# A change to a kernel

A Trainium2 kernel in raw Bass. Each change is traced through the code before it is run; then its result is given, and at the end why.

## The inputs

The reference program's inputs, by name, type and shape:

~~~text
x: float32 [32, 32, 128]
ctx_1024: float32 [32, 257, 128]
mask_BxSxS2_ik0: int32 [32, 32, 257]
mask_Bx1x1xS2_ik0: int32 [32, 1, 1, 257]
L0_xattn_Wq: float32 [128, 128]
L0_xattn_bq: float32 [128]
L0_xattn_Wk: float32 [128, 128]
L0_xattn_bk: float32 [128]
L0_xattn_Wv: float32 [128, 128]
L0_xattn_bv: float32 [128]
L0_xattn_Wo: float32 [128, 128]
L0_xattn_bo: float32 [128]
L0_attn_w_qkv: float32 [128, 384]
L0_attn_b_qkv: float32 [384]
L0_attn_w_proj: float32 [128, 128]
L0_attn_b_proj: float32 [128]
L0_ffn_ln_g: float32 [128]
L0_ffn_ln_b: float32 [128]
L0_ffn_abel_w: float32 [128, 128]
L0_ffn_abel_b: float32 [128]
L0_ffn_gate_w_moe: float32 [128, 8]
L0_ffn_gate_b_moe: float32 [8]
L0_ffn_w1: float32 [8, 128, 512]
L0_ffn_b1: float32 [8, 512]
L0_ffn_w2: float32 [8, 512, 128]
L0_ffn_b2: float32 [8, 128]
L0_ffn_gens: float32 [3, 128, 128]
L0_ffn_mix_w: float32 [256, 1]
L0_ffn_mix_b: float32 [1]
L1_xattn_Wq: float32 [128, 128]
L1_xattn_bq: float32 [128]
L1_xattn_Wk: float32 [128, 128]
L1_xattn_bk: float32 [128]
L1_xattn_Wv: float32 [128, 128]
L1_xattn_bv: float32 [128]
L1_xattn_Wo: float32 [128, 128]
L1_xattn_bo: float32 [128]
L1_attn_qK: float32 [128, 128]
L1_attn_qV: float32 [128, 128]
L1_attn_kK: float32 [128, 128]
L1_attn_kV: float32 [128, 128]
L1_attn_vK: float32 [128, 128]
L1_attn_vV: float32 [128, 128]
L1_attn_pK: float32 [128, 128]
L1_attn_pV: float32 [128, 128]
L1_attn_fK: float32 [512, 128]
L1_attn_fV: float32 [512, 128]
L1_ffn_router_w: float32 [8, 128]
L1_ffn_router_b: float32 [8]
L1_ffn_W: float32 [8, 128, 256]
L1_ffn_V: float32 [8, 128, 256]
L1_ffn_W_out: float32 [8, 256, 128]
~~~

## The kernel

This version passes the check below. Parts that the changes do not touch are left out, as marked.

~~~python
import concourse.bass as bass
from concourse import mybir
from contextlib import ExitStack
NB, NQ, NK, D = 32, 32, 257, 128
TOKENS = NB * NQ
P = 128
TILES = TOKENS // P
BPT = P // NQ
GROUPS = 2
TPG = TILES // GROUPS
GW = TPG * P
H, HD = 16, D // 16
HG = 4
HPG = H // HG
KC = NK // P
LAST = KC * P
NE, DF, DH = 8, 4 * D, 256
# ... lines 18 to 21 left out
def perceiver(nc, io, out_d):
# ... lines 23 to 25 left out
    with ctx:
        def sb(name, shape, dt=fp32):
            return ctx.enter_context(nc.sbuf_tensor(name, shape, dt))
# ... lines 29 to 42 left out
                           ("inv_rows", GROUPS), ("oT", GROUPS), ("k_p", GROUPS), ("kT", GROUPS))})
        in_stages.update({
            "q_p": {st: GROUPS for st in "bcef"}, "qT": {st: GROUPS for st in "bcef"},
# ... lines 46 to 52 stand in the diff
        in_stages.update({f"{w}_loaded{slot}": {"d": 16 * NE // 2, "g": n * 16 * NE // 2} for w, n in (("w1", 2), ("w2", 1)) for slot in range(2)})
        def stage_of(name):
            stage, _, rest = name.partition("_")
            return (stage, rest) if rest in in_stages and stage in in_stages[rest] else (None, name)
        def sem(name):
            name = stage_of(name)[1]
            if name not in sems:
                sems[name] = ctx.enter_context(nc.semaphore(name))
            return sems[name]
        def nth(name, n):
            stage, rest = stage_of(name)
            if stage is not None:
                stages = list(in_stages[rest])
                n = n + sum(in_stages[rest][st] for st in stages[:stages.index(stage)])
            return sem(name), n
        x = sb("x", [P, TILES, D])
        res = sb("res", [P, TILES, D])
        h = sb("h", [P, TILES, D])
        hT = sb("hT", [P, TOKENS])
# ... lines 72 to 82 left out
        ident = sb("ident", [P, P])
# ... lines 84 to 91 left out
        mean_var = sb("mean_var", [P, TILES, 2])
        var_eps = sb("var_eps", [P, 2, TILES])
        rstd = sb("rstd", [P, 2, TILES])
# ... lines 95 to 102 left out
        cols = sb("cols", [P, 16])
# ... lines 104 to 111 left out
        head_inv = sb("head_inv", [P, GROUPS, HG, TPG * HPG])
        taylor = sb("taylor", [P, 3, D])
        gen = sb("gen", [P, 3, D])
# ... lines 115 to 126 stand in the diff
        b1_rows = sb("b1_rows", [NE * 4, D])
        b1_cols = sb("b1_cols", [P, NE * 4])
        b1_now = sb("b1_now", [P, 2, 4])
        b2_rows = sb("b2_rows", [NE, D])
        w1 = sb("w1", [P, 2, DF])
        w2 = sb("w2", [P, 2, 4, D])
        iota_i = sb("iota_i", [P, NE], i32)
        iota8 = sb("iota8", [P, NE])
        logits = sb("logits", [P, TILES, NE])
# ... lines 136 to 138 left out
        top_p = sb("top_p", [P, 3, TILES])
        pick = sb("pick", [P, 2, TILES, NE])
        w_token = sb("w_token", [P, NE, TILES])
        w_tokenT = sb("w_tokenT", [NE, TOKENS])
# ... lines 143 to 156 left out
        f_sum = sb("f_sum", [P, 5, TILES])
        f_inv = sb("f_inv", [P, 5, TILES])
        routerT = sb("routerT", [P, NE])
# ... lines 160 to 166 stand in the diff
            return t[:, g * TPG:(g + 1) * TPG, :] if len(t.shape) == 3 else t[:, g * GW:(g + 1) * GW]
        def first_batches(t):
            return isinstance(t, int) and t == 0
        def later(step, t, slot, b, n):
            t, slot = (t, slot) if b + n < BPT else (t + 1, 1 - slot)
            if not (isinstance(t, int) and t == TILES):
# ... lines 173 to 177 left out
        def over_batches(eng, step):
            def pair(t0):
# ... lines 180 to 191 left out
        def link(eng, key, ins):
            eng.wait_ge(sem("step_" + key), mark(key, ins))
# ... lines 194 to 228 left out
        before = r1[:, G0:G0 + P]
# ... lines 230 to 240 left out
        abel = oT[:, :].rearrange("p (t d) -> p t d", t=TILES)
        moe = kT[:, :].rearrange("p (t d) -> p t d", t=TILES)
        moeT = aT
# ... lines 244 to 249 stand in the diff
            at = 2 * TOKENS + (2 * slot + part) * DF
            return parts[:, at:at + DF]
        def split_product(out, slot, cols_, g):
# ... lines 253 to 261 left out
        def _(sp):
            sp.dma_start(x[:, :, :], io["x"].rearrange("(t b) q d -> (b q) t d", t=TILES)).then_inc(sem("x_loaded"), 16)
            sp.dma_start(gen[:, :, :], io["L0_ffn_gens"].rearrange("i p n -> p i n")).then_inc(sem("gen_loaded"), 16)
            for i, name in enumerate(("L0_xattn_Wq", "L0_xattn_Wv", "L0_xattn_Wo", "L1_attn_pK")):
                sp.dma_start(w_a[:, i, :], io[name]).then_inc(sem("w_a_loaded"), 16)
            sp.dma_start(wk0[:, :], io["L0_xattn_Wk"]).then_inc(sem("b_w_loaded"), 16)
            for c, name in ((BQ0, "L0_xattn_bq"), (BV0, "L0_xattn_bv"), (BK0, "L0_xattn_bk")):
                sp.dma_start(cols[:, c:c + 1], io[name].rearrange("(p a) -> p a", a=1)).then_inc(sem("b_w_loaded"), 16)
            sp.dma_start(bo_row[:, :], io["L0_xattn_bo"].rearrange("(a n) -> a n", a=1).broadcast_to([P, D])).then_inc(sem("b_w_loaded"), 16)
            sp.dma_start(ctx_last[:, :], io["ctx_1024"][:, LAST, :]).then_inc(sem("ctx_last_loaded"), 16)
            for b in range(0, NB, 8):
                for c in range(KC):
                    sp.dma_start(ctx_keys[:, b:b + 8, c, :], io["ctx_1024"][b:b + 8, c * P:(c + 1) * P, :].rearrange("b k d -> k b d")).then_inc(sem(f"ctx_loaded{b // 8}"), 16)
            mask_i = r4[:, 0:TILES * NK].bitcast(i32).rearrange("p (t k) -> p t k", t=TILES)
            sp.dma_start(mask_i, io["mask_BxSxS2_ik0"].rearrange("(t b) q k -> (b q) t k", t=TILES)).then_inc(sem("mask0_loaded"), 16)
            sp.dma_start(w_qkv[:, :], io["L0_attn_w_qkv"]).then_inc(sem("c_w_loaded"), 16)
            sp.dma_start(w_proj[:, :], io["L0_attn_w_proj"]).then_inc(sem("c_w_loaded"), 16)
            for i, c in enumerate((BQ, BK, BV)):
                sp.dma_start(cols[:, c:c + 1], io["L0_attn_b_qkv"][i * D:(i + 1) * D].rearrange("(p a) -> p a", a=1)).then_inc(sem("c_w_loaded"), 16)
            sp.dma_start(bproj_row[:, :], io["L0_attn_b_proj"].rearrange("(a n) -> a n", a=1).broadcast_to([P, D])).then_inc(sem("c_w_loaded"), 16)
            for name, dst, src in (
                ("d", abel_w[:, :], io["L0_ffn_abel_w"]), ("d", gate_w[:, :], io["L0_ffn_gate_w_moe"]),
                ("d", cols[:, LN_G:LN_G + 1], io["L0_ffn_ln_g"].rearrange("(p a) -> p a", a=1)),
# ... lines 285 to 291 stand in the diff
            ):
                sp.dma_start(dst, src).then_inc(sem("d_w_loaded"), 16)
            for i, name in enumerate(("Wq", "Wk", "Wv", "Wo")):
                sp.dma_start(w_e[:, i, :], io["L1_xattn_" + name]).then_inc(sem("e_w_loaded"), 16)
            for c, name in ((BQ1, "bq"), (BK1, "bk"), (BV1, "bv")):
                sp.dma_start(cols[:, c:c + 1], io["L1_xattn_" + name].rearrange("(p a) -> p a", a=1)).then_inc(sem("e_w_loaded"), 16)
            sp.dma_start(bo1_row[:, :], io["L1_xattn_bo"].rearrange("(a n) -> a n", a=1).broadcast_to([P, D])).then_inc(sem("e_w_loaded"), 16)
            for i, name in enumerate(("qK", "kK", "vK")):
                sp.dma_start(w_b[:, i, :], io["L1_attn_" + name]).then_inc(sem("f_w_loaded"), 16)
            sp.dma_start(router_row[:, :], io["L1_ffn_router_b"].rearrange("(a n) -> a n", a=1).broadcast_to([P, NE])).then_inc(sem("g_w_loaded"), 16)
            sp.wait_ge(sem("b_av"), TILES)
            sp.dma_start(router_rows[:, :], io["L1_ffn_router_w"]).then_inc(sem("g_w_loaded"), 16)
            for i, name in enumerate(("qV", "kV", "vV", "pV")):
                sp.dma_start(w_v[:, i, :], io["L1_attn_" + name]).then_inc(sem("f_w_loaded"), 16)
            sp.dma_start(f_k, io["L1_attn_fK"].rearrange("(i p) d -> p i d", i=4)).then_inc(sem("f_w_loaded"), 16)
            sp.dma_start(f_v, io["L1_attn_fV"].rearrange("(i p) d -> p i d", i=4)).then_inc(sem("f_w_loaded"), 16)
            def load_expert(e, slot):
                sp.dma_start(w1[:, slot, :], w1_d(e)).then_inc(sem(f"d_w1_loaded{slot}"), 16)
                sp.dma_start(w2[:, slot, :, :], w2_d(e)).then_inc(sem(f"d_w2_loaded{slot}"), 16)
# ... lines 311 to 319 left out
            def load_mask(t, slot):
                src = io["mask_Bx1x1xS2_ik0"].rearrange("b a c k -> (a c) (b k)")[:, bass.ds(t * BPT * NK, BPT * NK)]
# ... lines 322 to 351 left out
        def pool_rstd(gp, ph, g, n):
            gp.wait_ge(*nth(ph + "_var", g + 1))
            sl = slice(g * TPG, (g + 1) * TPG)
            mh = minus_half[:, 0:n * TPG].rearrange("p (n t) -> p n t", n=n)
            nc.gpsimd.tensor_tensor(rstd[:, 0:n, sl], var_eps[:, 0:n, sl], mh, ALU.pow).then_inc(sem(ph + "_rstd"), 1)
# ... lines 357 to 360 left out
        def dve_k_heads(v, ph, g):
            v.wait_ge(*nth(ph + "_kT", g + 1))
            for j in range(TPG):
                src = kT[:, g * GW + j * P:g * GW + (j + 1) * P].rearrange("p (b k) -> p b k", b=BPT)
# ... lines 365 to 376 left out
        def pool_inv_tok(gp, ph, g):
            gp.wait_ge(*nth(ph + "_inv", g + 1))
            for j in range(TPG):
                dst = h[:, g * TPG + j, :].rearrange("p (a h d) -> p a h d", a=HG, h=HPG)
                i = nc.gpsimd.tensor_copy(dst, head_inv[:, g, :, j * HPG:(j + 1) * HPG].unsqueeze(3).broadcast_to([P, HG, HPG, HD]))
            i.then_inc(sem(ph + "_inv_tok"), 1)
# ... lines 383 to 396 left out
        def _(gp):
# ... lines 398 to 421 left out
            for g in range(GROUPS):
                pool_rstd(gp, "b", g, 1)
# ... lines 424 to 426 left out
            link(gp, "g", nc.gpsimd.memset(before[:, :], 1.0))
            nc.gpsimd.affine_select(out=before[:, :], in_=before[:, :], compare_op=ALU.is_ge, fill=0.0, base=-1,
                                    pattern=[[1, P]], channel_multiplier=-1).then_inc(sem("g_before"), 1)
            for g in range(GROUPS):
# ... lines 431 to 444 stand in the diff
                gp.wait_ge(sem("d_abel"), g + 1)
                nc.gpsimd.tensor_tensor(gx(x, g), gx(x, g), gx(abel, g), ALU.add).then_inc(sem("d_x_abel"), 1)
# ... lines 447 to 457 left out
            def prepare_queries(t, slot, b):
                nc.gpsimd.tensor_tensor(e_q[:, b, :].rearrange("p (g h q) -> p g h q", g=HG, h=HPG),
                                        qT[:, bass.ds(t * P + b * NQ, NQ)].unsqueeze(1).unsqueeze(1).broadcast_to([P, HG, HPG, NQ]),
                                        blk[:, :, :].unsqueeze(3).broadcast_to([P, HG, HPG, NQ]), ALU.mult).then_inc(sem("e_q"), 1)
# ... lines 462 to 489 left out
            for g in range(GROUPS):
                gp.wait_ge(sem("f_x2"), g + 1)
                nc.gpsimd.tensor_tensor(gx(x, g), gx(x, g), gx(res, g), ALU.add).then_inc(sem("f_x_res"), 1)
# ... lines 493 to 495 left out
        def dve_layer_norm(v, ph, g, src, twice=False):
            t0 = g * TPG
            for j in range(t0, t0 + TPG):
                i = nc.vector.bn_stats(stats[:, j, :], src[:, j, :])
            link(v, "v", i)
            for j in range(t0, t0 + TPG):
                i = nc.vector.bn_aggr(mean_var[:, j, :], stats[:, j, :])
            link(v, "v", i)
            var = mean_var[:, t0:t0 + TPG, 1:2].rearrange("p t a -> p (t a)")
            i = nc.vector.tensor_scalar(var_eps[:, 0, t0:t0 + TPG], var, EPS, None, ALU.add)
# ... lines 506 to 519 stand in the diff
            for j in range(TPG):
                i = nc.tensor.transpose(group_bank(g, k)[:, j * P:(j + 1) * P], src[:, g * TPG + j, :], ident[:, :])
            return i
# ... lines 523 to 608 left out
        def dve_split_x(v, ph):
            for g in range(GROUPS):
                high, low = gx(x_part(0), g), gx(x_part(1), g)
                v.wait_ge(*nth(ph + "_hT", g + 1))
                nc.vector.tensor_copy(high.bitcast(fp32r), gx(hT, g)).then_inc(sem(ph + "_x_high"), 1)
                v.wait_ge(*nth(ph + "_x_high", g + 1))
                nc.vector.tensor_tensor(low.bitcast(fp32r), gx(hT, g), high, ALU.subtract).then_inc(sem(ph + "_x_split"), 1)
        def dve_top2(v, ph):
# ... lines 617 to 621 left out
            nc.vector.tensor_tensor(top_p[:, 0, :], top8[:, :, 1:2].rearrange("p t a -> p (t a)"), top8[:, :, 0:1].rearrange("p t a -> p (t a)"),
                                    ALU.subtract).then_inc(sem(ph + "_top_diff"), 1)
            v.wait_ge(*nth(ph + "_top_diff", 1))
            link(v, "v", nc.vector.tensor_copy(top_f[:, :, :], top_index[:, :, 0:2]))
            for k in range(2):
                i = nc.vector.tensor_tensor(pick[:, k, :, :], iota8[:, :].unsqueeze(1).broadcast_to([P, TILES, NE]),
                                            top_f[:, :, k:k + 1].broadcast_to([P, TILES, NE]), ALU.is_equal)
            if ph == "g":
                link(v, "v", i)
                nc.vector.tensor_tensor(picked[:, :, :], pick[:, 0, :, :], pick[:, 1, :, :], ALU.add).then_inc(sem("g_picked_before"), 1)
# ... lines 632 to 646 stand in the diff
                    t = g * TPG + j
                    i = nc.vector.scalar_tensor_tensor(moe[:, t, :], bank[4 + g][:, j * P:(j + 1) * P],
                                                       w_token[:, :, :].rearrange("p e t -> p (e t)")[:, bass.ds(e * TILES + t, 1)],
                                                       moe[:, t, :], ALU.mult, ALU.add)
                i.then_inc(sem(ph + "_acc"), 1)
        @block.tensor
        def _(pe):
# ... lines 654 to 664 left out
                    i.then_inc(sem("taylor_p"), 1)
# ... lines 666 to 705 left out
            pe.wait_ge(sem("taylorT"), 1)
# ... lines 707 to 742 left out
            for g in range(GROUPS):
                pe_transpose_group(pe, g, h, 0, [("c_h", g + 1)]).then_inc(sem("c_hT_p"), 1)
            for g in range(GROUPS):
                pe.wait_ge(*nth("c_hT", g + 1))
                nc.tensor.matmul(group_bank(g, 1)[:, :], w_qkv[:, D:2 * D], gx(hT, g), start=True, stop=True).then_inc(sem("c_k_p"), 1)
                nc.tensor.matmul(group_bank(g, 2)[:, :], w_qkv[:, 0:D], gx(hT, g), start=True, stop=True).then_inc(sem("c_q_p"), 1)
# ... lines 749 to 751 left out
            for g in range(GROUPS):
                pe.wait_ge(*nth("c_obT", g + 1))
                for j in range(TPG):
# ... lines 755 to 761 stand in the diff
            for g in range(GROUPS):
                pe.wait_ge(*nth("d_hT", g + 1))
                for j in range(TPG):
                    t = g * TPG + j
                    i = nc.tensor.matmul(bank[7][:, t * NE:(t + 1) * NE], hT[:, t * P:(t + 1) * P], gate_w[:, :], start=True, stop=True)
            i.then_inc(sem("d_logits"), 1)
            def up(e, slot, first):
# ... lines 769 to 771 left out
                for n in range(8):
                    if not (first and n < 4):
# ... lines 774 to 793 stand in the diff
                for i_ in range(3):
# ... lines 795 to 843 stand in the diff
                pe.wait_ge(sem("e_v"), BPT * t + (b + 1))
                nc.tensor.matmul(bank[4][:, 0:NK], w_e[:, 1, :], ctxT[:, bass.ds(BPT * t + b, 1), :].rearrange("p a k -> p (a k)"),
# ... lines 846 to 852 left out
                i.then_inc(sem("e_v_p"), 1)
# ... lines 854 to 1031 left out
        def _(a_):
            def out_of_bank(dst, src, wait, done, bias=None, scale=None):
                a_.wait_ge(*nth(wait[0], wait[1]))
                if bias is None and scale is None:
                    i = nc.scalar.activation(dst, src, ACT.Copy)
                else:
                    i = nc.scalar.activation(dst, src, ACT.Identity, bias=bias if bias is not None else 0.0,
                                             scale=scale if scale is not None else 1.0)
                i.then_inc(sem(done), 1)
# ... lines 1041 to 1053 left out
            for t in range(TILES):
                a_.wait_ge(*nth("b_max", t + 1))
                nc.scalar.activation(b_probs(t), b_probs(t), ACT.Exp, bias=row_max[:, TILES + t:TILES + t + 1], scale=D ** -0.5,
                                     accum_out=row_sum[:, t:t + 1]).then_inc(sem("b_exp"), 1)
            for t in range(TILES):
                a_.wait_ge(sem("b_lastT"), t + 1)
                out_of_bank(b_probsT(t), bank[t][:, 0:LAST], ("b_pT", t + 1), "b_probsT")
            for t in range(TILES):
                a_.wait_ge(*nth("b_inv", t + 1))
# ... lines 1063 to 1067 left out
            a_.wait_ge(sem("c_w_loaded"), 16 * 6)
            for g in range(GROUPS):
                out_of_bank(gx(hT, g), group_bank(g, 0)[:, :], ("c_hT_p", g + 1), "c_hT")
            for g in range(GROUPS):
                out_of_bank(gx(kT, g), group_bank(g, 1)[:, :], ("c_k_p", g + 1), "c_kT", bias=cols[:, BK:BK + 1])
                out_of_bank(gx(qT, g), group_bank(g, 2)[:, :], ("c_q_p", g + 1), "c_qT", bias=cols[:, BQ:BQ + 1])
            act_self_attention(a_, "c", hT, "c_hT")
# ... lines 1075 to 1081 stand in the diff
            def gelu(e, slot):
                nc.scalar.activation(b1_now[:, slot, :], b1_cols[:, bass.ds(4 * e, 4)], ACT.Copy).then_inc(sem("b1_now"), 1)
                a_.wait_ge(sem("b1_now"), e + 1)
                for n in range(8):
                    c, g = n // GROUPS, n % GROUPS
                    a_.wait_ge(*nth("d_up", 8 * e + (n + 1)))
                    nc.scalar.activation(hidden(slot)[:, c, g * GW:(g + 1) * GW], bank[n % 4][:, :], ACT.Gelu,
# ... lines 1089 to 1099 stand in the diff
            with a_.Fori(1, NE // 2) as pair_of_experts:
                e = 2 * pair_of_experts
                gelu(e, 0)
                a_.wait_ge(sem("taylorT_p"), pair_of_experts + 1)
# ... lines 1104 to 1112 stand in the diff
            def exps(t, slot, b):
                a_.wait_ge(sem("e_masked"), BPT * t + (b + 1))
                for g in range(HG):
                    n = b * HG + g
                    i = nc.scalar.activation(e_probs[b][:, g, :], e_probs[b][:, g, :], ACT.Exp, bias=e_nmax[:, n:n + 1], scale=HD ** -0.5,
                                             accum_out=e_sum[:, n:n + 1])
                i.then_inc(sem("e_exp"), 1)
            def act_step(t, slot, b):
                later(values_out, t, slot, b, 2)
                a_.wait_ge(sem("e_p_last_p"), BPT * t + (b + 1))
                nc.scalar.activation(e_p_lastT[:, b % 2, :], bank[7][0:BPT * HG, 2 * P:3 * P], ACT.Copy).then_inc(sem("e_p_lastT"), 1)
                a_.wait_ge(sem("e_pT0"), BPT * t + (b + 1))
# ... lines 1125 to 1141 left out
            for g in range(GROUPS):
                a_.wait_ge(*nth("f3_max", g + 1))
                for j in range(TPG):
                    t = g * TPG + j
                    for k in range(3):
                        i = nc.scalar.activation(patterns(g)[:, j, k, :], group_bank(g, j)[:, k * D:(k + 1) * D], ACT.Exp,
                                                 bias=f_nmax[:, k, t:t + 1], scale=D ** -0.5, accum_out=f_sum[:, k, t:t + 1])
# ... lines 1149 to 1156 left out
            for g in range(GROUPS):
                a_.wait_ge(*nth("fp_max", g + 1))
                for j in range(TPG):
                    t = g * TPG + j
                    i = nc.scalar.activation(p_probs(g)[:, j, :], group_bank(g, 2)[:, j * D:(j + 1) * D], ACT.Exp,
                                             bias=f_nmax[:, 3, t:t + 1], scale=D ** -0.5, accum_out=f_sum[:, 3, t:t + 1])
# ... lines 1163 to 1165 left out
            for g in range(GROUPS):
                out_of_bank(gx(hT, g), group_bank(g, 1)[:, :], ("f2_hT_p", g + 1), "f2_hT")
            for g in range(GROUPS):
                for j in range(TPG):
                    t = g * TPG + j
                    a_.wait_ge(*nth("ff_max", t + 1))
                    nc.scalar.activation(f_probs(g)[:, j, :, :].rearrange("p c n -> p (c n)"), group_bank(g, j)[:, :], ACT.Exp,
                                         bias=f_nmax[:, 4, t:t + 1], scale=D ** -0.5, accum_out=f_sum[:, 4, t:t + 1]).then_inc(sem("ff_exp"), 1)
# ... lines 1174 to 1184 stand in the diff
                    a_.wait_ge(*nth("g_up", 8 * pair_of_experts + (k + 1)))
                    nc.scalar.activation(silu_b(n), bank[2 * (n % 2) + 1][:, :], ACT.Silu).then_inc(sem("g_silu"), 1)
        @block.vector
        def _(v):
            eye3 = ident[:, :].unsqueeze(1).broadcast_to([P, 3, D])
            bank3 = bank[4][:, 0:3 * P].rearrange("p (i n) -> p i n", i=3)
            def dve_expm_step(n):
                if n == 0:
                    v.wait_ge(sem("gen_loaded"), 16)
                    nc.vector.scalar_tensor_tensor(taylor[:, :, :], gen[:, :, :], 1.0 / (ORDER << SQUARINGS), eye3, ALU.mult, ALU.add).then_inc(sem("taylor"), 1)
                elif n < ORDER:
                    v.wait_ge(sem("taylor_p"), n)
                    nc.vector.scalar_tensor_tensor(taylor[:, :, :], bank3, 1.0 / ((ORDER - n) << SQUARINGS), eye3, ALU.mult, ALU.add).then_inc(sem("taylor"), 1)
# ... lines 1198 to 1237 left out
            for t in range(TILES):
                v.wait_ge(*nth("b_exp", t + 1))
                nc.vector.tensor_scalar(b_last[:, t, :], last_mask[:, t, :], b_probs(t)[:, LAST:NK], None, ALU.mult).then_inc(sem("b_last"), 1)
                nc.vector.reciprocal(row_inv[:, t:t + 1], row_sum[:, t:t + 1]).then_inc(sem("b_inv"), 1)
# ... lines 1242 to 1250 left out
            for g in range(GROUPS):
                dve_normalise(v, "c", g, x)
            dve_self_attention(v, "c", False)
            for g in range(GROUPS):
                v.wait_ge(*nth("c_x_bias", g + 1))
                v.wait_ge(*nth("c_projected", g + 1))
                nc.vector.tensor_tensor(gx(x, g), gx(x, g), group_bank(g, 2)[:, :].rearrange("p (j n) -> p j n", j=TPG), ALU.add).then_inc(sem("c_x"), 1)
            v.wait_ge(*nth("c_x", GROUPS))
# ... lines 1259 to 1267 stand in the diff
            dve_top2(v, "d")
            by_expert = w_token[:, :, :].rearrange("p e t -> p t e")
# ... lines 1270 to 1286 stand in the diff
                v.wait_ge(sem("taylorT_p"), pair_of_experts + 1)
                nc.vector.tensor_copy(taylor[:, :, :], bank[6][:, 0:3 * P].rearrange("p (i n) -> p i n", i=3)).then_inc(sem("taylor"), 1)
                dve_accumulate(v, "d", e - 1)
# ... lines 1290 to 1318 stand in the diff
                dve_normalise(v, "e", g, x)
            def keys_out(t, slot, b):
                v.wait_ge(sem("e_prep"), BPT * t + (b + 1))
                v.wait_ge(sem("e_k_p"), BPT * t + (b + 1))
                nc.vector.scalar_tensor_tensor(e_k[:, b, :], bank[4][:, 0:NK], cols[:, BK1:BK1 + 1], e_keep[:, b, :], ALU.add, ALU.mult).then_inc(sem("e_k"), 1)
                nc.vector.tensor_scalar(e_add[:, b, :], e_keep[:, b, :], 1.0, 10000.0 * HD ** 0.5, ALU.subtract, ALU.mult).then_inc(sem("e_add"), 1)
            def last_values_out(t, slot, b):
                if b == 0:
                    v.wait_ge(sem("e_v_last_p"), t + 1)
                    nc.vector.tensor_tensor(e_v_last[:, slot, :].rearrange("p (g f) -> p g f", g=HG),
                                            bank[7][0:BPT * HG, 3 * P:4 * P].rearrange("p (g f) -> p g f", g=HG),
                                            e_group[:, :].unsqueeze(2).broadcast_to([BPT * HG, HG, NQ]), ALU.mult).then_inc(sem("e_v_last"), 1)
# ... lines 1331 to 1341 left out
            def dve_step(t, slot, b):
# ... lines 1343 to 1353 left out
                nc.vector.tensor_tensor(e_scaled[:, 1, :, :], bank[7][:, 0:P].rearrange("p (h q) -> p h q", h=HPG), e_scaled[:, 0, :, :],
                                        ALU.mult).then_inc(sem("e_scaled"), 1)
                v.wait_ge(sem("e_scaled"), BPT * t + (b + 1))
                nc.vector.tensor_reduce(oT[:, bass.ds(t * P + b * NQ, NQ)], e_scaled[:, 1, :, :].rearrange("p h q -> p q h"),
                                        AX, ALU.add).then_inc(sem("e_done"), 1)
# ... lines 1359 to 1363 left out
            for g in range(GROUPS):
                v.wait_ge(*nth("e_x_bias", g + 1))
                v.wait_ge(*nth("e_projected", g + 1))
                nc.vector.tensor_tensor(gx(x, g), gx(x, g), group_bank(g, 0)[:, :].rearrange("p (j n) -> p j n", j=TPG), ALU.add).then_inc(sem("e_x"), 1)
            v.wait_ge(*nth("e_x", GROUPS))
# ... lines 1369 to 1375 stand in the diff
                    i = nc.vector.tensor_reduce(f_max[:, k0:k1, t:t + 1], scores_of(t), AX, ALU.max)
                link(v, "v", i)
                a, b = tiles[0], tiles[-1] + 1
                nc.vector.tensor_scalar(f_nmax[:, k0:k1, a:b], f_max[:, k0:k1, a:b], -D ** -0.5, None, ALU.mult).then_inc(sem(done), 1)
# ... lines 1380 to 1383 left out
            for g in range(GROUPS):
                v.wait_ge(*nth("f3_exp", g + 1))
                sl = slice(g * TPG, (g + 1) * TPG)
# ... lines 1387 to 1392 left out
            for g in range(GROUPS):
                v.wait_ge(*nth("fp_scores", g + 1))
                sl = slice(g * TPG, (g + 1) * TPG)
                link(v, "v", nc.vector.tensor_reduce(f_max[:, 3, sl], group_bank(g, 2)[:, :].rearrange("p (j n) -> p j n", j=TPG), AX, ALU.max))
                nc.vector.tensor_scalar(f_nmax[:, 3, sl], f_max[:, 3, sl], -D ** -0.5, None, ALU.mult).then_inc(sem("fp_max"), 1)
            for g in range(GROUPS):
                v.wait_ge(*nth("fp_exp", g + 1))
                sl = slice(g * TPG, (g + 1) * TPG)
# ... lines 1401 to 1417 left out
            for g in range(GROUPS):
                v.wait_ge(*nth("ff_exp", TPG * (g + 1)))
                sl = slice(g * TPG, (g + 1) * TPG)
# ... lines 1421 to 1460 left out
def kernel(**inputs):
# ... lines 1462 to 1466 left out
    arrays, io = {}, {}
    for name, value in inputs.items():
        a = _np.ascontiguousarray(value)
        arrays[f"in_{name}"] = a
        io[name] = nc.dram_tensor(f"in_{name}", a.shape, _mybir.dt.from_np(a.dtype), kind="ExternalInput").ap()
# ... lines 1472 to 1475 left out
~~~

## The check

Each version is built for the chip and then run in the instruction-level simulator with its race detector on. The run must end, and the outputs must be finite and agree with the reference within bounds. A version can fail by a data race, a semaphore race, a deadlock, NaN or inf, wrong values, a read of memory that it has not written, or a refusal by the build. The simulator fills memory that was never written with NaN and refuses most reads of bytes that still belong to an earlier tile.

## Change 1, to the kernel above

~~~diff
--- before.py
+++ after.py
@@ -46,7 +46,8 @@
             "x_bias": {st: GROUPS for st in "bce"}, "obT": {st: GROUPS for st in "ce"}, "projected": {st: GROUPS for st in "ce"},
             "x": {st: GROUPS for st in "cdef"}, "x_res": {st: GROUPS for st in "df"},
             "wT_p": {"m": 1, "b": 1, "d": 1, "f": 2, "g": 1}, "wT": {"m": 1, "b": 1, "d": 1, "f": 2, "g": 1},
-            "logits": {"d": 1, "g": 1}, "top_diff": {"d": 1, "g": 1}, "top_exp": {"d": 1, "g": 1},
+            "logits": {"d": 1, "g": 1}, "top_diff": {"d": 1, "g": 1}, "top_tanh": {"d": 1, "g": 1},
+            "normed": {st: GROUPS for st in "df"},
             "x_high": {st: GROUPS for st in "dg"}, "x_split": {st: GROUPS for st in "dg"}, "w1_high": {st: NE for st in "dg"}, "w1_split": {st: NE for st in "dg"},
             "up": {"d": 8 * NE, "g": 4 * NE}, "down": {st: GROUPS * NE for st in "dg"}, "acc": {st: GROUPS * (NE + 1) for st in "dg"},
         })
@@ -115,12 +116,14 @@
         genT = sb("genT", [P, 3, D])
         taylorT = sb("taylorT", [P, 3, D])
         pair = sb("pair", [P, D])
-        rot = sb("rot", [P, D])
+        rot = sb("rot", [P, D + 1])
+        rotT = sb("rotT", [P, D])
         abel_w = sb("abel_w", [P, D])
         abel_row = sb("abel_row", [P, D])
         gate_w = sb("gate_w", [P, NE])
         gate_row = sb("gate_row", [P, NE])
-        mix_row = sb("mix_row", [P, 2 * D])
+        mix_row = sb("mix_row", [P, D])
+        mix_half = sb("mix_half", [P, 1])
         mix_b = sb("mix_b", [P, 1])
         mix_z = sb("mix_z", [P, 3, TILES])
         mix_g = sb("mix_g", [P, TILES])
@@ -160,7 +163,7 @@
         router_row = sb("router_row", [P, NE])
         bank = [ctx.enter_context(nc.psum_tensor(f"bank{i}", [P, 512], fp32)) for i in range(8)]
         ctx_keys = r1[:, :].rearrange("p (b c d) -> p b c d", b=NB, c=KC)
-        BQ0, BV0, BQ, BK, BV, BK0, LN_G, LN_B, BQ1, BK1, BV1 = range(11)
+        BQ0, BV0, BQ, BK, BV, BK0, LN_G, LN_B, BQ1, BK1, BV1, MIX_B = range(12)
         def group_bank(g, k):
             return bank[4 * g + k]
         def gx(t, g):
@@ -244,6 +247,8 @@
         mixed = h
         def hidden(slot):
             return (r3 if slot == 0 else r4)[:, :].rearrange("p (c n) -> p c n", c=4)
+        def nonabel_p(g, half):
+            return bank[4 * g + half][:, 0:2 * (D + 1)].rearrange("p (j n) -> p j n", j=2)
         def x_part(part):
             return parts[:, part * TOKENS:(part + 1) * TOKENS]
         def w1_part(slot, part):
@@ -285,7 +290,8 @@
                 ("d", cols[:, LN_B:LN_B + 1], io["L0_ffn_ln_b"].rearrange("(p a) -> p a", a=1)),
                 ("d", abel_row[:, :], io["L0_ffn_abel_b"].rearrange("(a n) -> a n", a=1).broadcast_to([P, D])),
                 ("d", gate_row[:, :], io["L0_ffn_gate_b_moe"].rearrange("(a n) -> a n", a=1).broadcast_to([P, NE])),
-                ("d", mix_row[:, :], io["L0_ffn_mix_w"].rearrange("n a -> a n").broadcast_to([P, 2 * D])),
+                ("d", mix_row[:, :], io["L0_ffn_mix_w"][0:D, :].rearrange("n a -> a n").broadcast_to([P, D])),
+                ("d", cols[:, MIX_B:MIX_B + 1], io["L0_ffn_mix_w"][D:2 * D, :]),
                 ("d", mix_b[:, :], io["L0_ffn_mix_b"].rearrange("(a n) -> a n", a=1).broadcast_to([P, 1])),
                 ("d", b1_rows[:, :], io["L0_ffn_b1"].rearrange("e (c p) -> (e c) p", c=4)),
                 ("d", b2_rows[:, :], io["L0_ffn_b2"]),
@@ -431,14 +437,14 @@
                 pool_rstd(gp, "c", g, 1)
             for g in range(GROUPS):
                 pool_add_row(gp, "c", g, bproj_row, ("c_w_loaded", 16 * 6))
-            for g in range(GROUPS):
-                pool_inv_tok(gp, "c", g)
-            for g in range(GROUPS):
-                pool_rstd(gp, "d", g, 2)
             for e in range(2):
                 pool_split_w1(gp, "d", e, e)
             for g in range(GROUPS):
-                gp.wait_ge(*nth("d_h", g + 1))
+                pool_inv_tok(gp, "c", g)
+            for g in range(GROUPS):
+                pool_rstd(gp, "d", g, 2)
+            for g in range(GROUPS):
+                gp.wait_ge(*nth("d_normed", g + 1))
                 nc.gpsimd.tensor_tensor(gx(x, g), gx(x, g), gx(res, g), ALU.add).then_inc(sem("d_x_res"), 1)
             for g in range(GROUPS):
                 gp.wait_ge(*nth("d_x_res", g + 1))
@@ -506,14 +512,13 @@
             if twice:
                 i = nc.vector.tensor_scalar(var_eps[:, 1, t0:t0 + TPG], var, 1.0 + EPS, EPS * EPS, ALU.mult, ALU.add)
             i.then_inc(sem(ph + "_var"), 1)
-        def dve_normalise(v, ph, g, src, twice=False):
+        def dve_normalise(v, ph, g, src, n=0, dst=h, done="_h"):
             t0 = g * TPG
             v.wait_ge(*nth(ph + "_rstd", g + 1))
-            for n, dst in (((0, res), (1, h)) if twice else ((0, h),)):
-                for j in range(t0, t0 + TPG):
-                    i = nc.vector.tensor_scalar(dst[:, j, :], src[:, j, :], mean_var[:, j, 0:1], rstd[:, n, j:j + 1],
-                                                ALU.subtract, ALU.mult)
-            i.then_inc(sem(ph + "_h"), 1)
+            for j in range(t0, t0 + TPG):
+                i = nc.vector.tensor_scalar(dst[:, j, :], src[:, j, :], mean_var[:, j, 0:1], rstd[:, n, j:j + 1],
+                                            ALU.subtract, ALU.mult)
+            i.then_inc(sem(ph + done), 1)
         def pe_transpose_group(pe, g, src, k, ready):
             for s, n in ready:
                 pe.wait_ge(*nth(s, n))
@@ -632,15 +637,14 @@
                 for t in range(1, TILES):
                     v.wait_ge(sem("g_picked_before"), t)
                     nc.vector.tensor_tensor(picked_before[:, t, :], picked_before[:, t - 1, :], picked[:, t - 1, :], ALU.add).then_inc(sem("g_picked_before"), 1)
-            v.wait_ge(*nth(ph + "_top_exp", 1))
-            link(v, "v", nc.vector.tensor_scalar(top_p[:, 2, :], top_p[:, 1, :], 1.0, None, ALU.add))
-            link(v, "v", nc.vector.reciprocal(top_p[:, 0, :], top_p[:, 2, :]))
-            link(v, "v", nc.vector.tensor_tensor(top_p[:, 1, :], top_p[:, 1, :], top_p[:, 0, :], ALU.mult))
+            v.wait_ge(*nth(ph + "_top_tanh", 1))
+            nc.vector.tensor_scalar(top_p[:, 0, :], top_p[:, 1, :], -0.5, 0.5, ALU.mult, ALU.add)
+            link(v, "v", nc.vector.tensor_scalar(top_p[:, 2, :], top_p[:, 1, :], 0.5, 0.5, ALU.mult, ALU.add))
             for k in range(2):
-                i = nc.vector.tensor_tensor(pick[:, k, :, :], pick[:, k, :, :], top_p[:, k, :].unsqueeze(2).broadcast_to([P, TILES, NE]), ALU.mult)
+                i = nc.vector.tensor_tensor(pick[:, k, :, :], pick[:, k, :, :], top_p[:, 2 * k, :].unsqueeze(2).broadcast_to([P, TILES, NE]), ALU.mult)
             link(v, "v", i)
-        def dve_accumulate(v, ph, e):
-            for g in range(GROUPS):
+        def dve_accumulate(v, ph, e, groups=range(GROUPS)):
+            for g in groups:
                 v.wait_ge(*nth(ph + "_down", 2 * e + (g + 1)))
                 v.wait_ge(*nth(ph + "_acc", 2 * e + (g + 1)))
                 for j in range(TPG):
@@ -755,7 +759,7 @@
                     t = g * TPG + j
                     i = nc.tensor.matmul(group_bank(g, 2)[:, j * P:(j + 1) * P], oT[:, t * P:(t + 1) * P], w_proj[:, :], start=True, stop=True)
                 i.then_inc(sem("c_projected"), 1)
-            pe.wait_ge(sem("d_w_loaded"), 160)
+            pe.wait_ge(sem("d_w_loaded"), 176)
             for g in range(GROUPS):
                 pe_transpose_group(pe, g, h, 0, [("d_h", g + 1)]).then_inc(sem("d_hT_p"), 1)
             nc.tensor.transpose(group_bank(1, 1)[:, 0:4 * NE], b1_rows[:, :], ident[0:4 * NE, 0:4 * NE]).then_inc(sem("d_wT_p"), 1)
@@ -774,20 +778,22 @@
                         pe.wait_ge(sem("d_gelu"), 8 * e + (n - 3))
                     c, g = n // GROUPS, n % GROUPS
                     split_product(bank[n % 4][:, :], slot, slice(c * P, (c + 1) * P), g).then_inc(sem("d_up"), 1)
-            def down(e, slot):
-                pe.wait_ge(*nth(f"d_w2_loaded{slot}", 8 * (e - slot) + 16))
-                pe.wait_ge(sem("d_gelu"), 8 * e + 8)
-                for g in range(GROUPS):
+            def down(e, slot, g):
+                if g == 0:
+                    pe.wait_ge(*nth(f"d_w2_loaded{slot}", 8 * (e - slot) + 16))
+                    pe.wait_ge(sem("d_gelu"), 8 * e + 8)
+                if not (isinstance(e, int) and e == 0):
                     pe.wait_ge(*nth("d_acc", 2 * e + g + 1))
-                    for j in range(TPG):
-                        t = g * TPG + j
-                        for c in range(4):
-                            i = nc.tensor.matmul(bank[4 + g][:, j * P:(j + 1) * P], hidden(slot)[:, c, t * P:(t + 1) * P], w2[:, slot, c, :],
-                                                 start=c == 0, stop=c == 3)
-                    i.then_inc(sem("d_down"), 1)
+                for j in range(TPG):
+                    t = g * TPG + j
+                    for c in range(4):
+                        i = nc.tensor.matmul(bank[4 + g][:, j * P:(j + 1) * P], hidden(slot)[:, c, t * P:(t + 1) * P], w2[:, slot, c, :],
+                                             start=c == 0, stop=c == 3)
+                i.then_inc(sem("d_down"), 1)
             def squaring(k):
                 pe.wait_ge(sem("taylor"), k + (ORDER - 1))
                 pe.wait_ge(sem("taylorT"), k + 0)
+                pe.wait_ge(*nth("d_acc", 2 * GROUPS))
                 for i_ in range(3):
                     i = nc.tensor.matmul(bank[6][:, i_ * P:(i_ + 1) * P], taylorT[:, i_, :], taylor[:, i_, :], start=True, stop=True)
                 i.then_inc(sem("taylor_p"), 1)
@@ -795,49 +801,59 @@
                     i = nc.tensor.matmul(bank[7][:, i_ * P:(i_ + 1) * P], taylor[:, i_, :], taylorT[:, i_, :], start=True, stop=True)
                 i.then_inc(sem("taylorT_p"), 1)
             up(0, 0, True)
-            for g in range(GROUPS):
-                pe.wait_ge(*nth("d_wT", 1))
-                for j in range(TPG):
-                    t = g * TPG + j
-                    i = nc.tensor.matmul(bank[5 + g][:, j * P:(j + 1) * P], hT[:, t * P:(t + 1) * P], abel_w[:, :], start=True, stop=True)
+            pe.wait_ge(*nth("d_top_diff", 1))
+            pe.wait_ge(*nth("d_wT", 1))
+            for g in range(GROUPS):
+                for j in range(TPG):
+                    t = g * TPG + j
+                    i = nc.tensor.matmul(bank[6 + g][:, j * P:(j + 1) * P], hT[:, t * P:(t + 1) * P], abel_w[:, :], start=True, stop=True)
                 i.then_inc(sem("d_abel_p"), 1)
             up(1, 1, False)
             pe.wait_ge(sem("d_w_token"), 1)
             for g in range(GROUPS):
-                for j in range(TPG):
-                    t = g * TPG + j
-                    i = nc.tensor.transpose(bank[(4, 7)[g]][0:NE, j * P:(j + 1) * P], w_token[:, :, t], ident[:, :])
+                pe.wait_ge(sem("d_abel_s"), g + 1)
+                for j in range(TPG):
+                    t = g * TPG + j
+                    i = nc.tensor.transpose(bank[6 + g][0:NE, j * P:(j + 1) * P], w_token[:, :, t], ident[:, :])
                 i.then_inc(sem("d_w_tokenT_p"), 1)
             for g in range(GROUPS):
-                pe.wait_ge(sem("d_abel_s"), g + 1)
+                down(0, 0, g)
+            for g in range(GROUPS):
                 pe.wait_ge(sem("d_w_tokenT"), g + 1)
                 for j in range(TPG):
                     t = g * TPG + j
-                    i = nc.tensor.matmul(bank[5 + g][:, j * P:(j + 1) * P], w_tokenT[:, t * P:(t + 1) * P], b2_rows[:, :], start=True, stop=True)
+                    i = nc.tensor.matmul(bank[6 + g][:, j * P:(j + 1) * P], w_tokenT[:, t * P:(t + 1) * P], b2_rows[:, :], start=True, stop=True)
                 i.then_inc(sem("d_moe_b2"), 1)
-            pe.wait_ge(*nth("d_acc", GROUPS))
-            down(0, 0)
             with pe.Fori(1, NE // 2) as pair_of_experts:
                 e = 2 * pair_of_experts
                 up(e, 0, False)
                 squaring(pair_of_experts)
-                down(e - 1, 1)
+                for g in range(GROUPS):
+                    down(e - 1, 1, g)
                 up(e + 1, 1, False)
-                down(e, 0)
+                for g in range(GROUPS):
+                    down(e, 0, g)
             pe.wait_ge(sem("taylor"), ORDER + SQUARINGS)
             pe.wait_ge(sem("taylorT"), SQUARINGS + 1)
             nc.tensor.matmul(bank[6][:, 0:P], taylorT[:, 1, :], taylor[:, 2, :], start=True, stop=True).then_inc(sem("taylor_p"), 1)
-            down(NE - 1, 1)
+            down(NE - 1, 1, 0)
             pe.wait_ge(sem("pair"), 1)
-            nc.tensor.matmul(bank[6][:, 0:P], taylorT[:, 0, :], pair[:, :], start=True, stop=True).then_inc(sem("taylor_p"), 1)
-            for g in range(GROUPS):
-                pe_transpose_group(pe, g, moe, 3, [("d_acc", 2 * NE + g + 1)]).then_inc(sem("d_moeT_p"), 1)
+            nc.tensor.matmul(bank[6][:, 0:P], taylorT[:, 0, :], pair[:, :], start=True, stop=True)
+            nc.tensor.matmul(bank[7][:, 0:P], pair[:, :], taylorT[:, 0, :], start=True, stop=True).then_inc(sem("taylor_p"), 1)
+            down(NE - 1, 1, 1)
             pe.wait_ge(sem("rot"), 1)
+            nc.tensor.matmul(bank[7][:, P:P + 1], rotT[:, :], cols[:, MIX_B:MIX_B + 1], start=True, stop=True).then_inc(sem("rot_mix_p"), 1)
+            for g in range(GROUPS):
+                pe.wait_ge(*nth("d_acc", 2 * NE + g + 1))
+                for j in range(TPG):
+                    i = nc.tensor.transpose(bank[3 - g][:, j * P:(j + 1) * P], moe[:, g * TPG + j, :], ident[:, :])
+                i.then_inc(sem("d_moeT_p"), 1)
+            pe.wait_ge(sem("rot_mix"), 1)
             for g in range(GROUPS):
                 pe.wait_ge(sem("d_moeT"), g + 1)
                 for j in range(TPG):
                     t = g * TPG + j
-                    i = nc.tensor.matmul(group_bank(g, 2)[:, j * P:(j + 1) * P], moeT[:, t * P:(t + 1) * P], rot[:, :], start=True, stop=True)
+                    i = nc.tensor.matmul(nonabel_p(g, j // 2)[:, j % 2, :], moeT[:, t * P:(t + 1) * P], rot[:, :], start=True, stop=True)
                 i.then_inc(sem("d_nonabel"), 1)
             pe.wait_ge(sem("e_w_loaded"), 16 * 8)
             def keys(t, slot, b):
@@ -1075,7 +1091,8 @@
             for g in range(GROUPS):
                 a_.wait_ge(*nth("c_oT", g + 1))
                 nc.scalar.activation(gx(oT, g), gx(oT, g), ACT.Identity, bias=cols[:, BV:BV + 1]).then_inc(sem("c_obT"), 1)
-            a_.wait_ge(sem("d_w_loaded"), 160)
+            nc.scalar.preload_act_table(ACT.Gelu)
+            a_.wait_ge(sem("d_w_loaded"), 176)
             for g in range(GROUPS):
                 out_of_bank(gx(hT, g), group_bank(g, 0)[:, :], ("d_hT_p", g + 1), "d_hT", bias=cols[:, LN_B:LN_B + 1], scale=cols[:, LN_G:LN_G + 1])
             out_of_bank(b1_cols[:, :], group_bank(1, 1)[:, 0:4 * NE], ("d_wT_p", 1), "d_wT")
@@ -1089,11 +1106,11 @@
                                          bias=b1_now[:, slot, c:c + 1]).then_inc(sem("d_gelu"), 1)
             a_.wait_ge(*nth("d_wT", 1))
             a_.wait_ge(*nth("d_top_diff", 1))
-            nc.scalar.activation(top_p[:, 1, :], top_p[:, 0, :], ACT.Exp).then_inc(sem("d_top_exp"), 1)
+            nc.scalar.activation(top_p[:, 1, :], top_p[:, 0, :], ACT.Tanh, scale=0.5).then_inc(sem("d_top_tanh"), 1)
             gelu(0, 0)
             gelu(1, 1)
             for g in range(GROUPS):
-                out_of_bank(w_tokenT[:, g * GW:(g + 1) * GW], bank[(4, 7)[g]][0:NE, :], ("d_w_tokenT_p", g + 1), "d_w_tokenT")
+                out_of_bank(w_tokenT[:, g * GW:(g + 1) * GW], bank[6 + g][0:NE, :], ("d_w_tokenT_p", g + 1), "d_w_tokenT")
             for g in range(GROUPS):
                 a_.wait_ge(sem("d_abel_s"), g + 1)
                 nc.scalar.activation(gx(abel, g), gx(abel, g), ACT.Gelu).then_inc(sem("d_abel"), 1)
@@ -1104,9 +1121,12 @@
                 nc.scalar.activation(taylorT[:, :, :], bank[7][:, 0:3 * P].rearrange("p (i n) -> p i n", i=3), ACT.Copy).then_inc(sem("taylorT"), 1)
                 gelu(e + 1, 1)
             for g in range(GROUPS):
-                out_of_bank(gx(moeT, g), group_bank(g, 3)[:, :], ("d_moeT_p", g + 1), "d_moeT")
-            a_.wait_ge(sem("d_mix_z"), 1)
-            nc.scalar.activation(mix_g[:, :], mix_z[:, 2, :], ACT.Sigmoid, bias=mix_b[:, 0:1]).then_inc(sem("d_mix_g"), 1)
+                out_of_bank(gx(moeT, g), bank[3 - g][:, :], ("d_moeT_p", g + 1), "d_moeT")
+            for g in range(GROUPS):
+                sl = slice(g * TPG, (g + 1) * TPG)
+                a_.wait_ge(sem("d_mix_z"), g + 1)
+                nc.scalar.activation(mix_g[:, sl], mix_z[:, 2, sl], ACT.Tanh, bias=mix_half[:, 0:1], scale=0.5).then_inc(sem("d_mix_t"), 1)
+            nc.scalar.preload_act_table(ACT.Exp)
             def values_out(t, slot, b):
                 a_.wait_ge(sem("e_v_p"), BPT * t + (b + 1))
                 nc.scalar.activation(e_v[:, b, :, :], bank[4][:, 0:LAST].rearrange("p (c d) -> p c d", c=KC), ACT.Copy).then_inc(sem("e_v"), 1)
@@ -1174,11 +1194,12 @@
             for g in range(GROUPS):
                 for j in range(TPG):
                     out_of_bank(probsT(g)[:, j, :, :], group_bank(g, j)[:, :].rearrange("p (c n) -> p c n", c=4), ("ff_pT", g * TPG + j + 1), "f_fT")
+            nc.scalar.preload_act_table(ACT.Silu)
             out_of_bank(routerT[:, :], bank[2][:, 0:NE], ("g_wT_p", 1), "g_wT")
             for g in range(GROUPS):
                 out_of_bank(gx(hT, g), group_bank(g, 1)[:, :], ("g_hT_p", g + 1), "g_hT")
             a_.wait_ge(*nth("g_top_diff", 1))
-            nc.scalar.activation(top_p[:, 1, :], top_p[:, 0, :], ACT.Exp).then_inc(sem("g_top_exp"), 1)
+            nc.scalar.activation(top_p[:, 1, :], top_p[:, 0, :], ACT.Tanh, scale=0.5).then_inc(sem("g_top_tanh"), 1)
             with a_.Fori(0, NE // 2) as pair_of_experts:
                 for k in range(8):
                     n = k % 4
@@ -1259,9 +1280,11 @@
             for g in range(GROUPS):
                 dve_layer_norm(v, "d", g, x, twice=True)
             for g in range(GROUPS):
-                dve_normalise(v, "d", g, x, twice=True)
+                dve_normalise(v, "d", g, x, n=1)
             dve_split_x(v, "d")
-            v.wait_ge(sem("d_w_loaded"), 160)
+            for g in range(GROUPS):
+                dve_normalise(v, "d", g, x, dst=res, done="_normed")
+            v.wait_ge(sem("d_w_loaded"), 176)
             v.wait_ge(*nth("d_logits", 1))
             link(v, "v", nc.vector.tensor_tensor(logits[:, :, :], bank[7][:, 0:TILES * NE].rearrange("p (t e) -> p t e", t=TILES),
                                                  gate_row[:, :].unsqueeze(1).broadcast_to([P, TILES, NE]), ALU.add))
@@ -1270,17 +1293,24 @@
             nc.vector.tensor_tensor(by_expert, pick[:, 0, :, :], pick[:, 1, :, :], ALU.add).then_inc(sem("d_w_token"), 1)
             for g in range(GROUPS):
                 v.wait_ge(sem("d_abel_p"), g + 1)
-                nc.vector.tensor_tensor(gx(abel, g), bank[5 + g][:, :].rearrange("p (j n) -> p j n", j=TPG),
+                nc.vector.tensor_tensor(gx(abel, g), bank[6 + g][:, :].rearrange("p (j n) -> p j n", j=TPG),
                                         abel_row[:, :].unsqueeze(1).broadcast_to([P, TPG, D]), ALU.add).then_inc(sem("d_abel_s"), 1)
+            nc.vector.tensor_scalar(mix_half[:, :], mix_b[:, :], 0.5, None, ALU.mult)
+            for g in range(GROUPS):
+                v.wait_ge(*nth("d_down", g + 1))
+                for j in range(TPG):
+                    t = g * TPG + j
+                    i = nc.vector.tensor_scalar(moe[:, t, :], bank[4 + g][:, j * P:(j + 1) * P], w_token[:, 0, t:t + 1], None, ALU.mult)
+                i.then_inc(sem("d_acc"), 1)
             for g in range(GROUPS):
                 v.wait_ge(sem("d_moe_b2"), g + 1)
-                nc.vector.tensor_copy(gx(moe, g), bank[5 + g][:, :].rearrange("p (j n) -> p j n", j=TPG)).then_inc(sem("d_acc"), 1)
+                v.wait_ge(*nth("d_acc", g + 1))
+                nc.vector.tensor_tensor(gx(moe, g), bank[6 + g][:, :].rearrange("p (j n) -> p j n", j=TPG), gx(moe, g), ALU.add).then_inc(sem("d_acc"), 1)
             v.wait_ge(sem("d_abel"), GROUPS)
             for t in range(TILES):
-                i = nc.vector.tensor_tensor_reduce(out=mixed[:, t, :], in0=abel[:, t, :], in1=mix_row[:, 0:D], scale=1.0, scalar=0.0,
+                i = nc.vector.tensor_tensor_reduce(out=mixed[:, t, :], in0=abel[:, t, :], in1=mix_row[:, :], scale=1.0, scalar=0.0,
                                                    op0=ALU.mult, op1=ALU.add, accum_out=mix_z[:, 0, t:t + 1])
             link(v, "v", i)
-            dve_accumulate(v, "d", 0)
             with v.Fori(1, NE // 2) as pair_of_experts:
                 e = 2 * pair_of_experts
                 v.wait_ge(sem("taylor_p"), pair_of_experts + (ORDER - 1))
@@ -1290,29 +1320,30 @@
                 dve_accumulate(v, "d", e)
             v.wait_ge(sem("taylor_p"), ORDER + SQUARINGS)
             nc.vector.tensor_copy(pair[:, :], bank[6][:, 0:P]).then_inc(sem("pair"), 1)
-            dve_accumulate(v, "d", NE - 1)
+            dve_accumulate(v, "d", NE - 1, range(0, 1))
             v.wait_ge(sem("taylor_p"), ORDER + SQUARINGS + 1)
-            nc.vector.tensor_copy(rot[:, :], bank[6][:, 0:P]).then_inc(sem("rot"), 1)
+            nc.vector.tensor_copy(rot[:, 0:D], bank[6][:, 0:P])
+            nc.vector.tensor_copy(rotT[:, :], bank[7][:, 0:P]).then_inc(sem("rot"), 1)
+            dve_accumulate(v, "d", NE - 1, range(1, 2))
+            v.wait_ge(sem("rot_mix_p"), 1)
+            nc.vector.tensor_copy(rot[:, D:D + 1], bank[7][:, P:P + 1]).then_inc(sem("rot_mix"), 1)
             for g in range(GROUPS):
                 v.wait_ge(sem("d_nonabel"), g + 1)
-                for j in range(TPG):
-                    t = g * TPG + j
-                    nc_bank = group_bank(g, 2)[:, j * P:(j + 1) * P]
-                    i = nc.vector.tensor_tensor_reduce(out=mixed[:, t, :], in0=nc_bank, in1=mix_row[:, D:2 * D], scale=1.0, scalar=0.0,
-                                                       op0=ALU.mult, op1=ALU.add, accum_out=mix_z[:, 1, t:t + 1])
-            link(v, "v", i)
-            nc.vector.tensor_tensor(mix_z[:, 2, :], mix_z[:, 0, :], mix_z[:, 1, :], ALU.add).then_inc(sem("d_mix_z"), 1)
-            for g in range(GROUPS):
-                i = nc.vector.tensor_tensor(gx(mixed, g), group_bank(g, 2)[:, :].rearrange("p (j n) -> p j n", j=TPG), gx(abel, g), ALU.subtract)
-            link(v, "v", i)
-            v.wait_ge(sem("d_mix_g"), 1)
-            for g in range(GROUPS):
+                for half in range(2):
+                    sl = slice(g * TPG + 2 * half, g * TPG + 2 * half + 2)
+                    i = nc.vector.tensor_tensor(mix_z[:, 2, sl], mix_z[:, 0, sl], nonabel_p(g, half)[:, :, D:D + 1].rearrange("p j a -> p (j a)"), ALU.add)
+                i.then_inc(sem("d_mix_z"), 1)
+                for half in range(2):
+                    sl = slice(g * TPG + 2 * half, g * TPG + 2 * half + 2)
+                    nc.vector.tensor_tensor(mixed[:, sl, :], nonabel_p(g, half)[:, :, 0:D], abel[:, sl, :], ALU.subtract)
+            for g in range(GROUPS):
+                sl = slice(g * TPG, (g + 1) * TPG)
+                v.wait_ge(sem("d_mix_t"), g + 1)
+                link(v, "v", nc.vector.tensor_scalar(mix_g[:, sl], mix_g[:, sl], 0.5, 0.5, ALU.mult, ALU.add))
                 v.wait_ge(sem("d_x_abel"), g + 1)
                 for t in range(g * TPG, (g + 1) * TPG):
                     i = nc.vector.scalar_tensor_tensor(x[:, t, :], mixed[:, t, :], mix_g[:, t:t + 1], x[:, t, :], ALU.mult, ALU.add)
                 i.then_inc(sem("d_x"), 1)
-            v.wait_ge(*nth("d_x", GROUPS))
-            for g in range(GROUPS):
                 v.wait_ge(*nth("d_x", g + 1))
                 dve_layer_norm(v, "e", g, x)
             for g in range(GROUPS):
@@ -1369,7 +1400,9 @@
             for g in range(GROUPS):
                 dve_layer_norm(v, "f", g, x, twice=True)
             for g in range(GROUPS):
-                dve_normalise(v, "f", g, x, twice=True)
+                dve_normalise(v, "f", g, x, n=1)
+            for g in range(GROUPS):
+                dve_normalise(v, "f", g, x, dst=res, done="_normed")
             def negative_max(ph, kinds, tiles, scores_of, done):
                 k0, k1 = kinds
                 for t in tiles:
~~~

### Trace

1. The hunks in order.
 - `in_stages`: `top_exp` becomes `top_tanh`; `normed` added for d and f.
 - SBUF: `rot` gains a column; `rotT` and `mix_half` are new; `mix_row` is halved.
 - `cols`: index `MIX_B` is 11. `nonabel_p` is a view of banks 0, 1, 4, 5.
 - DMA: one more `d_w_loaded` load.
 - GpSimd: `pool_split_w1` for experts 0 and 1 moves ahead of `pool_inv_tok` for c; the `d_x_res` add waits on `d_normed`.
 - `dve_normalise` is split into one call per destination.
 - `dve_top2` uses tanh; `dve_accumulate` takes `groups`.
 - PE: `down` per group, abel and b2 in banks 6 and 7, expert 0 started without seeding, rotation also transposed, `moe` transposes in banks 3 and 2, product in `nonabel_p`.
 - ACT: table preloads, tanh gates per group.
 - DVE: matching changes, tail of d, normalise in d and f.

2. Does 176 match the loads? The d loads are abel_w, gate_w, LN_G, LN_B, abel_row, gate_row, mix_row, MIX_B, mix_b, b1_rows and b2_rows: 11 × 16 = 176. The printed waits on PE, ACT and DVE all use 176. `cols` is `[P, 16]`, so column 11 fits, and `[D:2 * D, :]` is `[128, 1]`.

3. Does the tanh form give the same probabilities? With diff = second − first logit and T = tanh(diff/2), the second's weight is 0.5 + 0.5T and the first's 0.5 − 0.5T. Row 0 receives `-0.5, 0.5`, row 2 receives `0.5, 0.5`, and `top_p[:, 2 * k, :]` selects them. ACT's read of row 0 precedes `top_tanh`, on which DVE waits before overwriting it. The `link` on the second op covers both, since the Trainium skill states that the VectorE queue is strict FIFO. Both d and g producers increment the new name.

4. Is `res` complete when GpSimd adds it in d? `dve_normalise(v, "d", g, x, dst=res, done="_normed")` writes it from `x` and increments; GpSimd waits `d_normed` g+1 before writing `x`. The other normalise, into `h`, read `x` earlier on the same queue. In f the add waits on `f_x2`, whose producer is left out. The `f_normed` increment has no printed waiter, but the DVE write comes directly after f's `h` normalisation, ahead of all the later f work of that engine.

5. The GpSimd hoist: can `pool_split_w1` write bytes that c still uses? It writes `w1_part`, columns 2·1024 onward of `parts`. The base of `parts` and the c buffers are left out. Before, the split followed `c_inv` and `d_var`; now only `c_var` and what the row add waits for are printed ahead of it. No overlap can be shown from printed lines; this remains an open residual. As for deadlock, w1 for experts 0 and 1 is queued by SP after `b_av`, which belongs to b, so c is not visibly needed for it.

6. PE start of d. Logits fill bank 7; DVE reads them before `d_top_diff`. `up(0, 0, True)` needs `d_gelu` from its fifth product; ACT issues gelu after `d_top_diff`, which needs only DVE and the already issued logits. No cycle. PE then waits `d_top_diff` and writes abel into banks 6 and 7. Bank 7 is free by that wait; bank 6 last held `c_projected` group 1, read by DVE before `c_x`, ahead of the d norm that produced `d_h`.

7. Banks 6 and 7 next: token transposes wait `d_abel_s` g+1 (DVE read abel) and `d_w_token`. ACT evacuates to `w_tokenT`; the b2 product waits `d_w_tokenT`. `squaring` waits `nth("d_acc", 2 * GROUPS)` = 4, which is after DVE read both b2 products. Each reuse is closed by a completion wait.

8. Expert 0 unseeded: `down(0, 0, g)` skips the `d_acc` wait. Bank 4 held `d_hT_p` of group 1, evacuated before `d_hT`; bank 5 held the b1 transpose, evacuated before `d_wT`, which PE waited on. DVE writes `moe` as bank × `w_token[:, 0, t]`. Is `w_token` complete for that same-engine read? PE waited `d_w_token` before issuing down, so `d_down` carries it.

9. `d_acc` by hand: expert 0 gives 1, 2; b2 adds wait 1, 2 and give 3, 4. Expert 1 waits 3, 4 and gives 5, 6. At pair 2, e = 4: experts 3 and 4 take it from 8 to 12. After pair 3 it is 16. Expert 7 group 0 waits 15 and gives 17, group 1 waits 16 and gives 18 = 2·9, the stage total. PE `down(1, 1, 0)` waits 3 and `down(7, 1, 1)` waits 16; both are reached without later PE work.

10. Rotation tail. PE issues the pair product, `down(7, 1, 0)`, then waits `pair`. DVE copies `pair` before accumulating. Bank 6 is then rewritten with T0·pair and bank 7 with pairᵀ·T0ᵀ, its transpose; the old bank 7 was evacuated by `taylorT` ≥ `SQUARINGS + 1`. The increment sits on the second matmul, and the skill says MATMULs complete in program order. DVE copies both, then `rot`.

11. `rot_mix_p`: lhsT `rotT` gives rot times the `MIX_B` column of `cols`, in bank 7 column P, after `rot` showed DVE's reads done. DVE's `accumulate` for group 1 needs down 16, issued before PE waits on `rot`. PE waits `rot_mix` only after issuing `rot_mix_p` and the transposes, whose waits 17 and 18 need no `rot_mix`. No cycle.

12. `moe` transposes go to banks 3 and 2: their last `up` results were consumed by `d_gelu` 64, awaited by `down(7, 1, 0)`. `nonabel_p` banks 0 and 1 are covered likewise; 4 and 5 by `d_acc` 17 and 18. Each half holds 2·129 = 258 fp32, 1032 bytes of a 2048-byte bank. Single matmuls with `start=True` do not accumulate, so clearing the bits of the neighbour keeps its data. Column 128 is moe·rot·w, the same as the removed reduce.

13. DVE reads column 128 with one PSUM input plus `mix_z[:, 0]`, linked earlier. ACT's tanh with `scale=0.5` and bias `mix_half` = 0.5·b, then 0.5T + 0.5, equals the sigmoid. `mix_half` was written earlier on the DVE queue than the `d_mix_z` op that ACT awaits. The `link` on `mix_g` also covers the `mixed` writes before it.

14. Does the e phase overwrite banks 0, 1, 4, 5 early? The old product sat in banks 2 and 6. `keys` and values use bank 4, yet the first PE call order in e is left out. If the e-norm transposes come first, `e_h` closes it, since DVE normalises after all reads of `nonabel_p`; a key product issued ahead of that would collide with the reads of `nonabel_p(1, 0)`. The printed lines do not show such an order, but do not exclude it.

15. In the tail, layer norm e for group 0 now runs before group 1's `x` update; slices of `x`, `stats`, `mean_var` and `var_eps` are per group, and `d_x` g+1 is awaited. `preload_act_table` touches no kernel buffer; the skill describes a table load as an ACT instruction.

16. Weighing: no printed line yields a fault. The riskiest new access is the `nonabel_p` write to banks 4 and 5, closed before by `d_acc` 17 and 18 and afterwards, most plausibly, by `e_h`. Residual doubt lies in the hoisted w1 split and the unseen e start, either of which would be a data race. The forecast is a pass.

Verdict before the run: it passes the check (chance of passing: 73 in 100).

### Result

The version failed with a data race.

~~~text
PsumBankConflict: PSUM bank conflict (core 0): DVE READ(bank4) and the earlier PE WRITE(bank4) both use PSUM bank 4, partitions 0-31, and nothing orders them: the earlier instruction is PE instruction #1145 and engine DVE is only synchronized with PE instructions through #1143.
Prior Instruction I-2049 :  PE Matmult out=[dt.float32@bank4_set+128:[[512, 128], [1, 128]]] in=[dt.float32@w_e_set+256:[[512, 128], [1, 128]], dt.float32@r6_set+2184:[[4096, 128], [1, 128]]] start_tensor_calc=True stop_tensor_calc=True tile_size=(128, 128) tile_position=(0, 0)  update:S[e_v_p]++1
Current Instruction I-5426 : DVE TensorTensor wait:S[d_nonabel]>=2 out=[dt.float32@mix_z_set+20:[[24, 128], [1, 2]]] in=[dt.float32@mix_z_set+4:[[24, 128], [1, 2]], dt.float32@bank4_set+128:[[512, 128], [129, 2]]] op=AluOpType.add 
~~~

## Trying a fix

Step 14's alternative is real, with the value product (`e_v_p`, PE #1145) in place of its key product: DVE is synchronised only through PE #1143 when it reads `nonabel_p(1, 0)` in bank 4. PE must wait for DVE's last such read; `d_x` 1 follows every read, subtracts included.

~~~diff
--- before.py
+++ after.py
@@ -857,4 +857,5 @@
                 i.then_inc(sem("d_nonabel"), 1)
             pe.wait_ge(sem("e_w_loaded"), 16 * 8)
+            pe.wait_ge(*nth("d_x", 1))
             def keys(t, slot, b):
                 pe.wait_ge(sem("e_v"), BPT * t + (b + 1))
~~~

The first `d_x` increment sits behind all `nonabel_p` reads of both groups on the DVE queue, so every e product follows them. It needs `d_nonabel`, `d_mix_t` and `d_x_abel`, none of which needs PE work beyond the new wait, so no cycle appears. No space or count total changes. The remaining risk is a second fault in the left-out e and f lines, such as the added `res` normalisation in f, hidden behind this one. Chance of passing: 88 in 100.

The patched version passed the check.

The run confirms that waiting for `d_x` 1 removes the conflict; a chip was not tried. It adds more order than needed: the wait also covers the gate and group 0's update of `x`, so early value products are held until both are done. Only products that write banks 0, 1, 4 or 5 need an order after these reads. A separate increment on group 1's last subtract would be a closer signal.

## Why change 1 failed

The message gives the rule: two engines' uses of one PSUM bank on the same partitions (here 0-31) need an order. Before the change the product sat in `group_bank(g, 2)`, banks 2 and 6, away from the early value product. A run on a chip could give wrong results: the value product can overwrite results not yet read, and the Trainium skill's PSUM page says simultaneous access to one bank and quadrant raises `PSUM_COLLISION` (not run).

The trace in hindsight. Step 14 reached the place and left both orders open. Step 16 took `e_h` as the most plausible closure and forecast a pass; that was false, since the value product writes bank 4 without waiting for `e_h`.

The first PE calls of phase e are in left-out lines, so only the message shows that the value product comes this early. The printed code still argues against a closure by `e_h`. The only PE wait printed between the nonabel loop and the phase-e functions is the one for `e_w_loaded`, a load. `values_out` takes `bank[4][:, 0:LAST]` after `e_v_p`, and `keys` multiplies `w_e[:, 1, :]` by `ctxT`: context work with neither `x` nor `h` as an operand. The diff also moved the product out of banks 2 and 6, which should have prompted a look at who uses bank 4 next.

Step 12 is right about who used the banks before, but that says nothing about the next writer. The other residual, the earlier `pool_split_w1`, is unchanged in the patched version, whose run raised no fault.

To carry over. When a product moves to other PSUM banks, check the next writer of each new bank as well as the last reader: find the wait that holds that writer until the product is read, especially where the next phase starts with work independent of the result.
